# A change to a kernel

A Trainium2 kernel in Tile. Each change is traced through the code before it is run; then its result is given, and at the end why.

## The inputs

From the reference program:

~~~python
kernel_name = 'mk_decoder_postln_d2_seqx_r4_b2f78e'
~~~

The reference program's inputs, by name, type and shape:

~~~text
x: float32 [4, 1024, 256]
ctx_1024: float32 [4, 154, 256]
mask_BxS2_bk0: bool [4, 154]
L0_attn_w_in: float32 [768, 256]
L0_attn_b_in: float32 [768]
L0_attn_w_out: float32 [256, 256]
L0_attn_b_out: float32 [256]
L0_xattn_Wq: float32 [1024, 256]
L0_xattn_bq: float32 [1024]
L0_xattn_Wk: float32 [1024, 256]
L0_xattn_bk: float32 [1024]
L0_xattn_Wv: float32 [1024, 256]
L0_xattn_bv: float32 [1024]
L0_xattn_Wo: float32 [256, 1024]
L0_xattn_bo: float32 [256]
L0_ffn_w1: float32 [1024, 256]
L0_ffn_conv_w: float32 [1024, 1, 3]
L0_ffn_conv_b: float32 [1024]
L0_ffn_w2: float32 [256, 1024]
L1_attn_W_query: float32 [256, 256]
L1_attn_W_key: float32 [256, 256]
L1_attn_W_value: float32 [256, 256]
L1_xattn_Wq: float32 [256, 256]
L1_xattn_bq: float32 [256]
L1_xattn_Wkv: float32 [256, 512]
L1_xattn_bkv: float32 [512]
L1_xattn_Wo: float32 [256, 256]
L1_xattn_bo: float32 [256]
L1_ffn_W_r: float32 [256, 256]
L1_ffn_W_k: float32 [256, 256]
L1_ffn_W_v: float32 [256, 256]
L1_ffn_mu_r: float32 [256]
L1_ffn_mu_k: float32 [256]
~~~

## The kernel

This version passes the check below. Parts that the changes do not touch are left out, as marked.

~~~python
from contextlib import ExitStack
import concourse.bass as bass
import concourse.tile as tile
from concourse import mybir
from concourse.masks import make_causal_mask, make_identity
from concourse._compat import with_exitstack
F32 = mybir.dt.float32
BF16 = mybir.dt.bfloat16
U8 = mybir.dt.uint8
AF = mybir.ActivationFunctionType
ALU = mybir.AluOpType
AX = mybir.AxisListType
PSUM = bass.MemoryType.PSUM
P = 128
NB = 4
S = 1024
E = 256
LK = 154
NC = S // P
# ... lines 20 to 24 left out
def decoder_kernel(ctx: ExitStack, tc: tile.TileContext, a: dict, out: bass.AP):
    nc = tc.nc
    ctx.enter_context(nc.allow_non_contiguous_dma(reason="small strided parameter loads"))
    const = ctx.enter_context(tc.tile_pool(name="const", bufs=1))
    xpool = ctx.enter_context(tc.tile_pool(name="x", bufs=1))
# ... lines 30 to 32 left out
    xwpool = second_weights.enter_context(tc.tile_pool(name="xw", bufs=1))
# ... lines 34 to 46 left out
        return load(src.partition_broadcast(P), [P, src.shape[0]], tag, pool=pool)
    xs = []
# ... lines 49 to 53 left out
    for b in range(NB):
        xs.append(xpool.tile([P, NC, E], F32, tag=f"x{b}", name=f"x{b}"))
# ... lines 56 to 66 left out
    l0x_bq = load(a["L0_xattn_bq"], [P, 8], "xbq", pool=xwpool)
    l0x_bk = load(a["L0_xattn_bk"], [P, 8], "xbk", pool=xwpool)
    l0x_bv = load(a["L0_xattn_bv"], [P, 8], "xbv", pool=xwpool)
    l0x_bo = load_bcast("L0_xattn_bo", "xbo", xwpool)
    ident = const.tile([P, P], F32, tag="ident", name="ident")
# ... lines 72 to 82 left out
    ctxT = const.tile([P, NB, 2, LK], F32, tag="ctxT", name="ctxT")
    for b in range(NB):
        nc.scalar.dma_start(
            out=ctxT[:, b, :, :], in_=a["ctxT"][b].rearrange("(e p) k -> p e k", p=P)
        )
    def layernorm(b, dst=None, c0=0, n=NC, scalar=False):
        xb = xs[b][:, c0 : c0 + n, :]
        st = small.tile([P, NC, nc.vector.BN_STATS_DIM], F32, tag="bnst", name="bnst", bufs=2)
        mv = small.tile([P, NC, nc.vector.BN_AGGR_DIM], F32, tag="bnmv", name="bnmv", bufs=2)
        for c in range(n):
            nc.vector.bn_stats(st[:, c, :], xb[:, c, :])
            nc.vector.bn_aggr(mv[:, c, :], st[:, c, :])
        ve = small.tile([P, NC], F32, tag="ve", name="ve", bufs=2)
        nc.vector.tensor_scalar(ve[:, :n], mv[:, :n, 1], EPS, None, ALU.add)
        rstd = small.tile([P, NC], F32, tag="rstd", name="rstd", bufs=2)
        nc.gpsimd.tensor_tensor(rstd[:, :n], ve[:, :n], neghalf[:, :n], ALU.pow)
        o = xb if dst is None else dst
        if scalar:
            nmr = small.tile([P, NC], F32, tag="nmr", name="nmr", bufs=2)
            nc.vector.scalar_tensor_tensor(nmr[:, :n], mv[:, :n, 0], -1.0, rstd[:, :n], ALU.mult, ALU.mult)
        for c in range(n):
            if scalar:
                nc.scalar.activation(
                    o[:, c, :], xb[:, c, :], AF.Identity, bias=nmr[:, c : c + 1], scale=rstd[:, c : c + 1]
                )
            else:
                nc.vector.tensor_scalar(
                    o[:, c, :], xb[:, c, :], mv[:, c, 0:1], rstd[:, c : c + 1], ALU.subtract, ALU.mult
                )
    def self_attention(wk, pss, psa):
        def pe(ins):
            tc.keep_in_program_order(ins)
        def mm(o, l, r, start, stop):
            pe(nc.tensor.matmul(o, l, r, start=start, stop=stop))
        def bank():
            return pss.tile([P, 512], F32, tag="s", name="s")
        bq4 = wk.tile([P, 2], F32, tag="bq4", name="bq4", bufs=1)
        nc.vector.tensor_scalar(bq4, l0a_bq, 0.25, None, ALU.mult)
# ... lines 121 to 124 left out
        nc.vector.tensor_reduce(
            row16, ident.rearrange("p (g r) -> p g r", g=4)[:, :, 16], AX.X, ALU.add
        )
        kpads, qpads = [], []
        for i in range(3):
            kp = wk.tile([P, S], F32, tag=f"kp{i}", name=f"kp{i}", bufs=1)
            nc.vector.memset(kp, 0.0)
            nc.vector.tensor_scalar(kp, kp, row16, None, ALU.add)
# ... lines 133 to 137 left out
        vts, nmps, nmts = [], [], []
        for i in range(2):
            vt = wk.tile([P, NC, H, 32], F32, tag=f"v{i}", name=f"v{i}", bufs=1)
            nc.gpsimd.memset(vt, 0.0)
            nc.gpsimd.memset(vt[:, :, :, 16:17], 1.0)
            vts.append(vt)
            nmp = wk.tile([P, 4, NC, 3], F32, tag=f"nmp{i}", name=f"nmp{i}", bufs=1)
            nc.gpsimd.memset(nmp, -3.0e38)
            nmps.append(nmp)
            nmt = wk.tile([P, NC, 4, 32], F32, tag=f"nmt{i}", name=f"nmt{i}", bufs=1)
            nc.gpsimd.memset(nmt, 0.0)
            nmts.append(nmt)
        bo2 = wk.tile([P, E], F32, tag="bo2", name="bo2", bufs=1)
        t = bank()
        for e in range(2):
            bvb = wk.tile([P, P], F32, tag="bvb", name="bvb", bufs=1)
            nc.vector.tensor_scalar(bvb, ones, l0a_bv[:, e : e + 1], None, ALU.mult)
            mm(t[:, :E], bvb, l0a_wo[:, e, :], e == 0, e == 1)
        nc.vector.tensor_tensor(bo2, t[:, :E], l0a_bo, ALU.add)
        events = []
        def at(when, f, *args):
            events.append((when, len(events), f, args))
        xTs, ons, sts, qss, pts, accs, ots = {}, {}, {}, {}, {}, {}, {}
        def x_transposed(b, e, q):
            if (e, q) == (0, 0):
                xTs[b] = wk.tile([P, 2, S], F32, tag="xT", name="xT", bufs=1)
            t = bank()
            for j in range(4):
                pe(nc.tensor.transpose(
                    t[:, j * P : (j + 1) * P], xs[b][:, 4 * q + j, e * P : (e + 1) * P], ident
                ))
            (nc.vector.tensor_copy, nc.scalar.copy)[e](xTs[b][:, e, q * 512 : (q + 1) * 512], t)
        def later_x(b):
            pe(load_x(b))
        def values(b, i):
            t = bank()
            for j in range(2):
                c = 2 * i + j
                for e in range(2):
                    mm(
                        t[:, j * E : (j + 1) * E],
                        xTs[b][:, e, c * P : (c + 1) * P],
                        l0a_w[:, e, 2 * E :],
                        e == 0,
                        e == 1,
                    )
            (nc.vector.tensor_copy, nc.scalar.copy)[i % 2](
                vts[b % 2][:, 2 * i : 2 * i + 2, :, 0:16],
                t.rearrange("p (c h d) -> p c h d", c=2, h=H),
            )
        def projected(kind, i, q):
# ... lines 189 to 192 left out
            t = bank()
            for e in range(2):
                mm(
                    t,
                    l0a_w[:, e, w0 + h * P : w0 + (h + 1) * P],
                    xTs[b][:, e, q * 512 : (q + 1) * 512],
# ... lines 199 to 220 left out
        def a_unit(s, u, pair):
            t = [bank() for _ in range(2)]
            qt, kt, nmp = qpads[s % 2], kpads[s % 3], nmps[s % 2]
            rows = [slice(64 * pair + 32 * g, 64 * pair + 32 * g + 32) for g in range(2)]
            rounds = []
            if u < 7:
                for qc, k0, n, c0 in a_units[u]:
                    rounds.append([
                        (
                            t[g][:, c0 : c0 + n], qt[rows[g], qc * P : (qc + 1) * P],
                            kt[rows[g], k0 : k0 + n], True, True,
# ... lines 232 to 234 left out
                def after():
                    for g in range(2):
                        for qc, k0, n, c0 in a_units[u]:
                            i = 2 if k0 else 1
                            nc.vector.tensor_reduce(
                                nmp[:, 2 * pair + g, qc, i : i + 1], t[g][:, c0 : c0 + n], AX.X, ALU.max
                            )
            else:
                q0 = 4 * (u - 7)
                for j in range(4):
                    cols = slice((q0 + j) * P, (q0 + j + 1) * P)
                    rounds.append([
                        (t[g][:, j * P : (j + 1) * P], qt[rows[g], cols], kt[rows[g], cols], j == 0, False)
# ... lines 248 to 258 left out
        def shifted_queries(s):
# ... lines 260 to 264 left out
            for q in range(2):
                t = bank()
                for j in range(4):
                    pe(nc.tensor.transpose(
                        t[:, j * P : (j + 1) * P], nmt[:, 4 * q + j, :, :].rearrange("p g r -> p (g r)"), ident
                    ))
                cols = slice(q * 512, (q + 1) * 512)
                nc.vector.tensor_tensor(qs[:, cols], t, qpads[s % 2][:, cols], ALU.add)
# ... lines 273 to 275 left out
        def width(qh, kc):
            return 512 - P * max(0, kc - 4 * qh)
        def b_unit(s, i, pair):
            qh, pieces = b_sets[i]
            t = [bank() for _ in range(2)]
            kt, qt = kpads[s % 3], qss[s]
            rows = [slice(64 * pair + 32 * g, 64 * pair + 32 * g + 32) for g in range(2)]
            total = sum(width(qh, kc) for kc, _ in pieces)
            rounds = []
            for kc, c0 in pieces:
                n = width(qh, kc)
                rounds.append([
                    (
                        t[g][:, c0 : c0 + n], kt[rows[g], kc * P : (kc + 1) * P],
                        qt[rows[g], (qh + 1) * 512 - n : (qh + 1) * 512], True, True,
# ... lines 291 to 293 left out
            def after():
# ... lines 295 to 297 left out
                for c0 in [c0 for kc, c0 in pieces if kc >= 4 * qh]:
                    v = p[:, :, c0 : c0 + P]
# ... lines 300 to 303 left out
                pts[s, i, pair] = p
            return rounds, after
        def together(*units):
            made = [f(*args) for f, *args in units]
            for r in range(max(len(rounds) for rounds, _ in made)):
                for rounds, _ in made:
# ... lines 310 to 312 left out
            for _, after in reversed(made):
                after()
        def weighted(s, i):
            b, t4 = divmod(s, 4)
            qh, pieces = b_sets[i]
            first, last = i in (0, 3), i in (2, 9)
            if first:
                accs[s, qh] = psa.tile([P, 512], F32, tag="o", name="acc")
            acc = accs[s, qh]
            p2 = [pts.pop((s, i, pair)) for pair in range(2)]
            for kc, c0 in pieces:
                n = width(qh, kc)
                for g in range(4):
                    mm(
                        acc[32 * g : 32 * g + 32, 512 - n : 512],
                        vts[b % 2][:, kc, 4 * t4 + g, :],
                        p2[g // 2][:, g % 2, c0 : c0 + n],
                        first,
                        last,
                    )
            if last:
                if qh == 0:
                    ots[s] = wk.tile([P, S], F32, tag="ot", name="ot")
                nc.scalar.copy(ots[s][:, qh * 512 : (qh + 1) * 512], acc)
        def normalised(s, i):
            b, t4 = divmod(s, 4)
            if t4 == 0 and i == 0:
                ons[b] = wk.tile([P, NC, E], F32, tag="on", name="on", bufs=1)
            ot = ots[s]
            c0 = 4 * i
            on = ons[b][:, :, t4 * 64 : (t4 + 1) * 64].rearrange("p c (g d) -> p c g d", g=4)
            t = bank()
            for j in range(4):
                c = c0 + j
                pe(nc.tensor.transpose(t[:, j * P : (j + 1) * P], ot[:, c * P : (c + 1) * P], ident))
# ... lines 348 to 350 left out
            nc.vector.tensor_tensor(
                on[:, c0 : c0 + 4],
                v[:, :, :, 0:16],
                rs.unsqueeze(3).to_broadcast([P, 4, 4, 16]),
                ALU.mult,
            )
        def turned_back(b, e, q):
            if (e, q) == (0, 0):
                ots[b, "n"] = wk.tile([P, 2, S], F32, tag="onT", name="onT", bufs=1)
            t = bank()
            for j in range(4):
                pe(nc.tensor.transpose(
                    t[:, j * P : (j + 1) * P], ons[b][:, 4 * q + j, e * P : (e + 1) * P], ident
                ))
            nc.scalar.copy(ots[b, "n"][:, e, q * 512 : (q + 1) * 512], t)
        def out_projected(b, i):
            onT = ots[b, "n"]
            t = bank()
# ... lines 369 to 379 left out
            nc.vector.tensor_tensor(
                y, t.rearrange("p (c n) -> p c n", c=2), bo2.unsqueeze(1).to_broadcast([P, 2, E]), ALU.add
            )
            xb = xs[b][:, 2 * i : 2 * i + 2, :]
            nc.vector.scalar_tensor_tensor(xb, y, 0.0, xb, ALU.max, ALU.add)
            nc.vector.scalar_tensor_tensor(xb, y, 0.0, xb, ALU.min, ALU.add)
# ... lines 386 to 388 left out
        for b in range(NB):
            t0 = 4 * b * T
            for i in range(4):
                q, e = divmod(i, 2)
                if b:
                    at(t0 - 2 * T + (3.5, 7.5, 9.5, 11.5)[i], x_transposed, b, e, q)
                else:
                    at(-60 + i + q, x_transposed, b, e, q)
                at(t0 + (i // 2 - 1) * T + (3.5, 7.5)[i % 2], values, b, i)
                at(t0 + 5 * T + 3.5 + 4 * i, turned_back, b, e, q)
                at(t0 + (i // 2 + 7) * T + (11.5, 15.5)[i % 2] if b < 3 else t0 + 6 * T + i, out_projected, b, i)
        for i in range(2 * NB):
# ... lines 401 to 411 left out
        for s in range(4 * NB):
# ... lines 413 to 417 left out
            for i in range(10):
                at((s + 1) * T + (2 * i + 4.5 if i < 8 else 20.1 + 0.3 * (i - 8)), weighted, s, i)
        for s in range(4 * NB + 1):
            for j in range(18):
                units = []
                if s < 4 * NB:
                    units.append((a_unit, s, (7, 8, 0, 1, 2, 3, 4, 5, 6)[j // 2], 1 - j % 2))
                if s > 0:
                    units.append((b_unit, s - 1, j // 2, j % 2))
                at(s * T + 1 + j, together, *units)
            if s > 0:
                at(s * T + 19, together, *[(b_unit, s - 1, 9, pair) for pair in range(2)])
        for _, _, f, args in sorted(events, key=lambda e: e[:2]):
            f(*args)
    with (
        tc.tile_pool(name="l0a", bufs=2) as wk,
        tc.tile_pool(name="ps_l0a", bufs=7, space=PSUM) as pss,
        tc.tile_pool(name="ps_l0o", bufs=1, space=PSUM) as psa,
    ):
        self_attention(wk, pss, psa)
    first_weights.close()
    more_weights = ExitStack()
    xwpool = more_weights.enter_context(tc.tile_pool(name="xw2", bufs=1))
    l0x_wq = load_kxn("L0_xattn_wq", "xw0", xwpool)
    l0x_wv = load_kxn("L0_xattn_wv", "xw2", xwpool)
    l0x_wo = load_kxn("L0_xattn_wo", "xw3", xwpool)
    quantised = {}
    for name, c in (("L0_ffn_w1", 2), ("L0_ffn_w2", 8)):
        quantised[name] = (
# ... lines 447 to 459 stand in the diff
        for i in range(5):
            p = wk.tile([P, 4 * P + 4 * KR], F32, tag=f"p{i}", name=f"p{i}", bufs=1)
            nc.gpsimd.memset(p, 0.0)
            ps.append(p)
        for i in range(2):
            vr = wk.tile([P, 4, P], F32, tag=f"vr{i}", name=f"vr{i}", bufs=1)
            nc.gpsimd.memset(vr, 0.0)
# ... lines 467 to 478 stand in the diff
        xTs, kts, vts, qts, pts, prs, ots, rss = {}, {}, {}, {}, {}, {}, {}, {}
        def weight_quant(name):
            w = wk.tile([P, 2048], F32, tag="wf", name="wf", bufs=1)
            src = a[name].rearrange("(c p) n -> p c n", p=P)
# ... lines 483 to 489 stand in the diff
            sc = small.tile([P, 1], F32, tag="wsc", name="wsc")
            nc.vector.reciprocal(sc, mean)
# ... lines 492 to 506 stand in the diff
            if i == 0:
                kts[b] = wk.tile([P, 8, LK], F32, tag="kt", name="kt")
            t = slot()
            for j in range(4):
                t8 = 4 * i + j
                o = t[:, j // 2, (j % 2) * 256 : (j % 2) * 256 + LK]
                for e in range(2):
                    mm(o, l0x_wk[:, e, t8 * P : (t8 + 1) * P], ctxT[:, b, e, :], e == 0, e == 1)
            nc.vector.tensor_tensor(
                kts[b][:, 4 * i : 4 * i + 4, :],
                t.rearrange("p a (c n) -> p (a c) n", c=2)[:, :, :LK],
# ... lines 518 to 561 stand in the diff
            for i in range(2):
                for g in range(2):
                    rows = slice(64 * g, 64 * g + 64)
                    mm(t[:, g, i, :], qts[s][rows, i, j * P : (j + 1) * P], kts[b][rows, 2 * t4 + i, :], True, True)
            nmx = small.tile([P, 2, 2], F32, tag="nmx", name="nmx")
            ssum = small.tile([P, 2, 2], F32, tag="ssum", name="ssum")
            rs = small.tile([P, 2, 2], F32, tag="rs", name="rs")
            nc.vector.tensor_reduce(nmx.rearrange("p i g -> p g i"), t, AX.X, ALU.max, negate=True)
            u = wk.tile([P, 4, LK], F32, tag="u", name="u", bufs=3)
            for i in range(2):
                for g in range(2):
                    nc.scalar.activation(
                        u[:, 2 * i + g, :], t[:, g, i, :], AF.Exp,
                        bias=nmx[:, i, g : g + 1], accum_out=ssum[:, i, g : g + 1],
                    )
            nc.vector.reciprocal(rs, ssum)
            p = ps[(4 * s + j) % 5]
            rs = rs.rearrange("p i g -> p (i g)")
            for h in range(4):
                nc.gpsimd.tensor_scalar(
                    p[:, h * P : (h + 1) * P], u[:, h, :P], rs[:, h : h + 1], 1.0, ALU.mult, ALU.mult
                )
            nc.gpsimd.tensor_tensor(
                p[:, 4 * P :].rearrange("p (h n) -> p h n", h=4)[:, :, :LR],
                u[:, :, P:],
                rs.unsqueeze(2).to_broadcast([P, 4, LR]),
                ALU.mult,
            )
        def turned(s, j):
            if j == 0:
# ... lines 592 to 663 stand in the diff
    mid_weights = ExitStack()
    mpool = mid_weights.enter_context(tc.tile_pool(name="w3", bufs=1))
    cw = load(a["L0_ffn_conv_w"], [P, 8, 3], "cw", pool=mpool)
    cb = load(a["L0_ffn_conv_b"], [P, 8], "cb", pool=mpool)
    l1a_wqT = load_kxn("L1_attn_W_query", "aw1", mpool)
    l1a_wkT = load_kxn("L1_attn_W_key", "aw2", mpool)
    l1a_wv = load_kxn("L1_attn_W_value", "aw3", mpool)
    l1x_w = load_kxn("L1_xattn_wqkv", "qkv")
    l1x_bq = load(a["L1_xattn_bq"], [P, 4], "bq")
    l1x_bk = load(a["L1_xattn_bk"], [P, 4], "bk")
    l1x_bv = load(a["L1_xattn_bv"], [P, 2], "bv")
    l1x_wo = load_kxn("L1_xattn_wo", "wo")
    l1x_bo = load_bcast("L1_xattn_bo", "bo")
    wr = load_kxn("L1_ffn_W_r", "fw1")
    wkk = load_kxn("L1_ffn_W_k", "fw2")
    wv = load_kxn("L1_ffn_W_v", "fw3")
    mus = load(a["L1_ffn_mu"], [P, 2, 2], "mus")
    def feed_forward_and_attention(wk, pss, pst, psf):
        def pe(ins):
            tc.keep_in_program_order(ins)
        def mm(o, l, r, start, stop):
            pe(nc.tensor.matmul(o, l, r, start=start, stop=stop))
        def slot():
            return pss.tile([P, 2, 512], F32, tag="s", name="s")
        def bank():
            return pst.tile([P, 512], F32, tag="t", name="t")
# ... lines 690 to 700 left out
        def at(when, f, *args):
            events.append((when, len(events), f, args))
        scs, dqs, sc2s, dq2s, xqTs, rows, gts, ams, gqs = {}, {}, {}, {}, {}, {}, {}, {}, {}
        def act_scales(amax, wmean):
            am = small.tile([P, NC], F32, tag="am", name="am", bufs=2)
            nc.vector.tensor_scalar(am, amax, 1e-5, None, ALU.max)
            sc = small.tile([P, NC], F32, tag="sc", name="sc", bufs=4)
            nc.vector.reciprocal(sc, am)
            nc.vector.tensor_scalar(sc, sc, 127.0, None, ALU.mult)
            dq = small.tile([P, NC], F32, tag="dq", name="dq", bufs=4)
            nc.vector.tensor_scalar(dq, am, wmean, 1.0 / 127.0, ALU.mult, ALU.mult)
            return sc, dq
        def token_scales(b):
            amax = small.tile([P, NC], F32, tag="amax", name="amax", bufs=2)
            nc.vector.tensor_reduce(amax, xs[b], AX.X, ALU.max, apply_absolute_value=True)
            scs[b], dqs[b] = act_scales(amax, w1m)
        def quantised_x(b, q):
            if q == 0:
                xqTs[b] = wk.tile([P, 2, S], BF16, tag="xqT", name="xqT", bufs=1)
            ts = [fbank(BF16) for _ in range(2)]
            xr = wk.tile([P, 4, E], F32, tag="xr", name="xr", bufs=1)
            nc.vector.tensor_tensor(
                xr, xs[b][:, 4 * q : 4 * q + 4, :],
                scs[b][:, 4 * q : 4 * q + 4].unsqueeze(2).to_broadcast([P, 4, E]), ALU.mult,
            )
            xq = wk.tile([P, 4, E], BF16, tag="xq", name="xq", bufs=1)
            nc.vector.tensor_scalar(xq, xr, RND, RND, ALU.add, ALU.subtract)
# ... lines 728 to 730 left out
            for e in range(2):
                nc.scalar.copy(xqTs[b][:, e, q * 512 : (q + 1) * 512], ts[e])
        def token_rows(b, kind, tag, q):
            if q == 0:
                rows[b, tag] = wk.tile([P, S], F32, tag=tag, name=tag, bufs=1)
            t = fbank()
            vals = kind[b]
            for j in range(4):
                c = 4 * q + j
                pe(nc.tensor.transpose(
                    t[:, j * P : (j + 1) * P], vals[:, c : c + 1].to_broadcast([P, P]), ident
                ))
            nc.scalar.copy(rows[b, tag][:, q * 512 : (q + 1) * 512], t)
        def hidden(b, hc):
# ... lines 745 to 748 left out
            for q in range(2):
                t = fbank()
                cols = slice(q * 512, (q + 1) * 512)
                for e in range(2):
                    mm(t, w1q[:, e, hc * P : (hc + 1) * P], xqTs[b][:, e, cols], e == 0, e == 1)
                nc.vector.tensor_tensor(
                    ht[:, 1 + q * 512 : 1 + (q + 1) * 512], t, rows[b, "dq"][:, cols], ALU.mult
# ... lines 756 to 760 left out
            nc.vector.scalar_tensor_tensor(g, ht[:, 0:S], cw[:, hc, 0:1], g, ALU.mult, ALU.add)
            nc.vector.scalar_tensor_tensor(g, ht[:, 2 : S + 2], cw[:, hc, 2:3], g, ALU.mult, ALU.add)
# ... lines 763 to 770 left out
        def hidden_scales(b, q):
            if q == 0:
                scs[b, "a"] = small.tile([P, NC], F32, tag="amax2", name="amax2", bufs=2)
            t = fbank()
            for j in range(4):
                c = 4 * q + j
                pe(nc.tensor.transpose(t[:, j * P : (j + 1) * P], ams[b][:, c * P : (c + 1) * P], ident))
# ... lines 778 to 782 left out
        def quantised_hidden(b, hc):
# ... lines 784 to 786 left out
            nc.vector.tensor_tensor(g, g, rows[b, "sc"], ALU.mult)
            nc.vector.tensor_scalar(gqs[b][:, hc, :], g, RND, RND, ALU.add, ALU.subtract)
        def fed_forward(b, k):
# ... lines 790 to 797 left out
            for i in range(2):
                c = 2 * k + i
                xb = xs[b][:, c, :]
                nc.vector.scalar_tensor_tensor(
                    xb, t[:, i * E : (i + 1) * E], dq2s[b][:, c : c + 1], xb, ALU.mult, ALU.add
# ... lines 803 to 806 left out
        def joined_weight():
            t = slot()
# ... lines 809 to 811 left out
            nc.vector.tensor_scalar(am_w, t[:, :, :E], 0.0625, None, ALU.mult)
        xTs, qts, vts, pts, ptTs = {}, {}, {}, {}, {}
        def x_transposed(b, e):
            if e == 0:
                xTs[b] = wk.tile([P, 2, S], F32, tag="xT", name="xT", bufs=1)
            t = slot()
            for c in range(NC):
                pe(nc.tensor.transpose(
                    t[:, c // 4, (c % 4) * P : (c % 4 + 1) * P], xs[b][:, c, e * P : (e + 1) * P], ident
                ))
            nc.scalar.copy(xTs[b][:, e, :], t.rearrange("p a n -> p (a n)"))
        def queries(b, m):
            if m == 0:
                qts[b] = wk.tile([P, 2, S], F32, tag="qt", name="qt", bufs=1)
            t = slot()
            for q in range(2):
                for e in range(2):
                    mm(
                        t[:, q, :], am_w[:, e, m * P : (m + 1) * P], xTs[b][:, e, q * 512 : (q + 1) * 512],
                        e == 0, e == 1,
                    )
            nc.scalar.copy(qts[b][:, m, :], t.rearrange("p a n -> p (a n)"))
        def values(b, i):
            if i == 0:
                vts[b] = wk.tile([P, NC, E], F32, tag="v", name="v", bufs=1)
            t = slot()
            for j in range(4):
                c = 4 * i + j
                for e in range(2):
                    mm(
                        t[:, j // 2, (j % 2) * E : (j % 2 + 1) * E], xTs[b][:, e, c * P : (c + 1) * P],
                        l1a_wv[:, e, :], e == 0, e == 1,
                    )
            nc.scalar.copy(
                vts[b][:, 4 * i : 4 * i + 4, :], t.rearrange("p a (c n) -> p (a c) n", c=2)
            )
        def scores(b, c):
            t = slot()
            for q in range(2):
                for m in range(2):
                    mm(
                        t[:, q, :], xTs[b][:, m, c * P : (c + 1) * P], qts[b][:, m, q * 512 : (q + 1) * 512],
# ... lines 854 to 863 left out
            pts[b, c] = p, rs
        def turned(b, c):
            p, _ = pts[b, c]
            pt = ptTs[b, c] = wk.tile([P, NC, P], F32, tag="pt", name="pt")
            for q in range(2):
                t = bank()
                for j in range(4):
                    i = 4 * q + j
                    pe(nc.tensor.transpose(t[:, j * P : (j + 1) * P], p[:, i * P : (i + 1) * P], ident))
                nc.scalar.copy(pt[:, 4 * q : 4 * q + 4, :], t.rearrange("p (j n) -> p j n", j=4))
        def weighted(b, c):
            _, rs = pts.pop((b, c))
            pt = ptTs.pop((b, c))
            y = bank()
            for i in range(NC):
                mm(y[:, :E], pt[:, i, :], vts[b][:, i, :], i == 0, i == NC - 1)
            nc.vector.scalar_tensor_tensor(
                xs[b][:, c, :], y[:, :E], rs, xs[b][:, c, :], ALU.mult, ALU.add
            )
            if c % 4 == 3:
                layernorm(b, None, c - 3, 4, True)
        T = 100
        at(T - 5, joined_weight)
        for b in range(NB):
# ... lines 888 to 902 left out
            for e in range(2):
                at(t0 + 1.5 * e, x_transposed, b, e)
                at(t0 + 3 + 4 * e, queries, b, e)
                at(t0 + 11 + 4 * e, values, b, e)
            for c in range(NC):
                at(t0 + 19 + 9 * c, scores, b, c)
                at(t0 + 19 + 9 * c + 11, turned, b, c)
                at(t0 + 19 + 9 * c + 14, weighted, b, c)
        for _, _, f, args in sorted(events, key=lambda e: e[:2]):
            f(*args)
    with (
        tc.tile_pool(name="mid", bufs=2) as wk,
        tc.tile_pool(name="ps_ms", bufs=2, space=PSUM) as pss,
        tc.tile_pool(name="ps_mt", bufs=2, space=PSUM) as pst,
        tc.tile_pool(name="ps_mf", bufs=2, space=PSUM) as psf,
    ):
        feed_forward_and_attention(wk, pss, pst, psf)
    mid_weights.close()
    def cross_attention_and_feed_forward(wk, pss, psa):
        def pe(ins):
            tc.keep_in_program_order(ins)
        def mm(o, l, r, start, stop):
            pe(nc.tensor.matmul(o, l, r, start=start, stop=stop))
        def bank():
            return pss.tile([P, 512], F32, tag="s", name="s")
        LR = LK - P
        KR = 32
        bq4 = wk.tile([P, 4], F32, tag="bq4", name="bq4", bufs=1)
        nc.vector.tensor_scalar(bq4, l1x_bq, 0.25, None, ALU.mult)
# ... lines 932 to 934 left out
        vts, vrs, krs, nmts = [], [], [], []
        for i in range(2):
# ... lines 937 to 939 left out
            vts.append(vt)
            vr = wk.tile([P, 4, P], F32, tag=f"vr{i}", name=f"vr{i}", bufs=1)
            nc.gpsimd.memset(vr, 0.0)
            for g in range(4):
                nc.gpsimd.memset(vr[KR * g : KR * g + LR, :, KR * g + 16 : KR * g + 17], 1.0)
            vrs.append(vr)
# ... lines 946 to 948 left out
            nmt = wk.tile([P, NC, 4, 32], F32, tag=f"nmt{i}", name=f"nmt{i}", bufs=1)
            nc.gpsimd.memset(nmt, 0.0)
            nmts.append(nmt)
        bo2 = wk.tile([P, E], F32, tag="bo2", name="bo2", bufs=1)
        t = bank()
        for e in range(2):
            bvb = wk.tile([P, P], F32, tag="bvb", name="bvb", bufs=1)
            nc.vector.tensor_scalar(bvb, ones, l1x_bv[:, e : e + 1], None, ALU.mult)
            mm(t[:, :E], bvb, l1x_wo[:, e, :], e == 0, e == 1)
        nc.vector.tensor_tensor(bo2, t[:, :E], l1x_bo, ALU.add)
        events = []
        def at(when, f, *args):
            events.append((when, len(events), f, args))
        xTs, bos, mfs, ons, kts, qts, pts, ots = {}, {}, {}, {}, {}, {}, {}, {}
        def mask(b):
# ... lines 964 to 966 left out
            nc.vector.tensor_scalar(mf, m8, NEG, None, ALU.mult)
# ... lines 968 to 972 left out
            nc.vector.tensor_scalar(nan0, nan0, 0.0, None, ALU.mult)
            bos[b] = wk.tile([P, E], F32, tag="bo", name="bo")
            nc.vector.tensor_scalar(bos[b], bo2, nan0, None, ALU.add)
        def x_transposed(b, e, q):
            if (e, q) == (0, 0):
                xTs[b] = wk.tile([P, 2, S], F32, tag="xT", name="xT", bufs=1)
            t = bank()
            for j in range(4):
                pe(nc.tensor.transpose(
                    t[:, j * P : (j + 1) * P], xs[b][:, 4 * q + j, e * P : (e + 1) * P], ident
                ))
            (nc.vector.tensor_copy, nc.scalar.copy)[e](xTs[b][:, e, q * 512 : (q + 1) * 512], t)
        def keys(b, i):
# ... lines 986 to 988 left out
            t = bank()
            for j in range(2):
                t4 = 2 * i + j
                o = t[:, j * 256 : j * 256 + LK]
                w0 = 512 + t4 * P
                for e in range(2):
                    mm(o, l1x_w[:, e, w0 : w0 + P], ctxT[:, b, e, :], e == 0, False)
                mm(o, sel, mfs[b], False, True)
            tiles = slice(2 * i, 2 * i + 2)
            nc.vector.tensor_tensor(
# ... lines 999 to 1001 left out
                ALU.add,
            )
            for g in range(4):
                rows = slice(32 * g, 32 * g + 32)
                nc.gpsimd.tensor_copy(krs[b % 2][rows, tiles, KR * g : KR * g + LR], kt[rows, tiles, P:])
        def values(b):
            t = bank()
            wv = l1x_w[:, :, 1024 : 1024 + E]
            for e in range(2):
                mm(t[:, :E], ctxT[:, b, e, :P], wv[:, e, :], e == 0, e == 1)
            nc.scalar.copy(vts[b % 2][:, :, 0:16], t[:, :E].rearrange("p (h d) -> p h d", h=H))
        def last_values(b):
            t = bank()
            wv = l1x_w[:, :, 1024 : 1024 + E]
            for e in range(2):
                for g in range(4):
                    mm(
                        t[KR * g : KR * g + LR, :64].rearrange("p (t d) -> p t d", d=16),
                        ctxT[:, b, e, P:],
# ... lines 1021 to 1024 left out
            for g in range(4):
                rows = slice(KR * g, KR * g + LR)
# ... lines 1027 to 1030 left out
        def queries(s, q):
            b, t4 = divmod(s, 4)
            if q == 0:
                qts[s] = wk.tile([P, S], F32, tag="qt", name="qt", bufs=3)
            t = bank()
            cols = slice(q * 512, (q + 1) * 512)
            for e in range(2):
                mm(t, l1x_w[:, e, t4 * P : (t4 + 1) * P], xTs[b][:, e, cols], e == 0, e == 1)
            nc.scalar.activation(qts[s][:, cols], t, AF.Identity, bias=bq4[:, t4 : t4 + 1], scale=0.25)
        def highest(s, u):
            b, t4 = divmod(s, 4)
            chunks = range(3 * u, min(3 * u + 3, NC))
            ts = [bank() for _ in range(4)]
            for i, c in enumerate(chunks):
                for g in range(4):
                    rows = slice(32 * g, 32 * g + 32)
# ... lines 1047 to 1057 left out
        def shifted(s, q):
# ... lines 1059 to 1064 left out
            qt = qts[s][:, q * 512 : (q + 1) * 512]
            nc.vector.tensor_tensor(qt, t, qt, ALU.add)
        def main_scores(s, qh):
            b, t4 = divmod(s, 4)
            ts = [bank() for _ in range(4)]
            for g in range(4):
                rows = slice(32 * g, 32 * g + 32)
# ... lines 1072 to 1075 left out
        def last_scores(s, qh):
            b, t4 = divmod(s, 4)
            t = bank()
            mm(t, krs[b % 2][:, t4, :], qts[s][:, qh * 512 : qh * 512 + 512], True, True)
            p = pts[s, qh, 4] = wk.tile([P, 512], F32, tag="pr", name="pr", bufs=3)
            nc.scalar.activation(p, t, AF.Exp)
        def weighted(s, qh):
            b, t4 = divmod(s, 4)
            acc = psa.tile([P, 512], F32, tag="o", name="acc")
            for g in range(4):
                mm(
                    acc[32 * g : 32 * g + 32, :], vts[b % 2][:, 4 * t4 + g, :], pts.pop((s, qh, g)),
                    True, False,
                )
            mm(acc, vrs[b % 2][:, t4, :], pts.pop((s, qh, 4)), False, True)
            if qh == 0:
                ots[s] = wk.tile([P, S], F32, tag="ot", name="ot")
            nc.scalar.copy(ots[s][:, qh * 512 : (qh + 1) * 512], acc)
        def normalised(s, i):
            b, t4 = divmod(s, 4)
            if t4 == 0 and i == 0:
                ons[b] = wk.tile([P, NC, E], F32, tag="on", name="on", bufs=1)
            c0 = 4 * i
# ... lines 1099 to 1112 left out
        def turned(b, e, q):
            if (e, q) == (0, 0):
                ots[b, "n"] = wk.tile([P, 2, S], F32, tag="onT", name="onT", bufs=1)
# ... lines 1116 to 1121 left out
        def out_projected(b, i):
# ... lines 1123 to 1131 left out
            xb = xs[b][:, 2 * i : 2 * i + 2, :]
# ... lines 1133 to 1135 left out
        def biased(b, c):
# ... lines 1137 to 1167 left out
        def fed_forward(b, k):
# ... lines 1169 to 1179 left out
            xb = xs[b][:, 2 * k : 2 * k + 2, :]
            nc.gpsimd.tensor_tensor(xb, xb, th.rearrange("p (c n) -> p c n", c=2), ALU.add)
            if k % 2:
                c0 = 2 * k - 2
# ... lines 1184 to 1225 left out
        for _, _, f, args in sorted(events, key=lambda e: e[:2]):
            f(*args)
    with (
        tc.tile_pool(name="l1x", bufs=2) as wk,
        tc.tile_pool(name="ps_l1x", bufs=7, space=PSUM) as pss,
        tc.tile_pool(name="ps_l1y", bufs=1, space=PSUM) as psa,
# ... lines 1232 to 1296 left out
~~~

## The check

Each version is built for the chip and then run in the instruction-level simulator with its race detector on. The run must end, and the outputs must be finite and agree with the reference within bounds. A version can fail by a data race, a semaphore race, a deadlock, NaN or inf, wrong values, a read of memory that it has not written, or a refusal by the build. The simulator fills memory that was never written with NaN and refuses most reads of bytes that still belong to an earlier tile. Tile gives a tile its slot at its first write; tiles of one tag take their slots in the order in which the code first writes them, while other ready work may be reordered; a deadlock over slots is found when the kernel is built. The race detector takes semaphore waits and drains, with what follows from them, as order. Queue order serves between TensorE's matmuls and transposes, except in the row-tile case below; on another engine it does not order a compute instruction's write after an earlier compute instruction's read, whatever the distance. It also counts as data races, when nothing orders them, two engines on one PSUM bank and 32-partition quadrant, reads included; two matmuls from different row tiles of one tiling mode into one bank and quadrant; and two Pool instructions in which different Q7 cores both read or both write the same 16 partitions, the cores being counted from each operand's start partition. A wait on an engine's compute instruction covers its earlier compute instructions. Most reads of SBUF or PSUM bytes last written under another tensor's name are refused, padding included.

## Change 1, to the kernel above

~~~diff
--- before.py
+++ after.py
@@ -447,13 +447,15 @@
             fpool.tile([P, c, 2048 // c], BF16, tag=name, name=name),
             fpool.tile([P, 1], F32, tag=name + "_mean", name=name + "_mean"),
         )
-    def wide_cross_attention(wk, pss, pst, pso):
+    def wide_cross_attention(wk, pss, pst):
         def pe(ins):
             tc.keep_in_program_order(ins)
         def mm(o, l, r, start, stop):
             pe(nc.tensor.matmul(o, l, r, start=start, stop=stop))
         def slot():
             return pss.tile([P, 2, 512], F32, tag="s", name="s")
+        def bank():
+            return pst.tile([P, 512], F32, tag="t", name="t")
         LR = LK - P
         KR = 32
         ps, vrs = [], []
@@ -467,12 +469,12 @@
             vrs.append(vr)
         bo2 = wk.tile([P, E], F32, tag="bo2", name="bo2", bufs=1)
         def output_bias():
-            t = slot()
+            t = bank()
             for p8 in range(8):
-                bvb = wk.tile([P, P], F32, tag="bvb", name="bvb")
+                bvb = wk.tile([P, P], F32, tag="bvb", name="bvb", bufs=1)
                 nc.vector.tensor_scalar(bvb, ones, l0x_bv[:, p8 : p8 + 1], None, ALU.mult)
-                mm(t[:, 0, :E], bvb, l0x_wo[:, p8, :], p8 == 0, p8 == 7)
-            nc.vector.tensor_tensor(bo2, t[:, 0, :E], l0x_bo, ALU.add)
+                mm(t[:, :E], bvb, l0x_wo[:, p8, :], p8 == 0, p8 == 7)
+            nc.vector.tensor_tensor(bo2, t[:, :E], l0x_bo, ALU.add)
         events = []
         def at(when, f, *args):
             events.append((when, len(events), f, args))
@@ -483,7 +485,7 @@
             nc.sync.dma_start(out=w.rearrange("p (c n) -> p c n", c=src.shape[1]), in_=src)
             asum = small.tile([P, 1], F32, tag="asum", name="asum")
             nc.vector.tensor_reduce(asum, w, AX.X, ALU.add, apply_absolute_value=True)
-            t = pst.tile([P, 512], F32, tag="t", name="t")
+            t = bank()
             pe(nc.tensor.matmul(t[:, 0:1], ones, asum, start=True, stop=True))
             wq, mean = quantised[name]
             nc.vector.tensor_scalar(mean, t[:, 0:1], 1.0 / (P * 2048), 1e-5, ALU.mult, ALU.max)
@@ -492,15 +494,15 @@
             nc.vector.tensor_scalar(w, w, sc, RND, ALU.mult, ALU.add)
             nc.vector.tensor_scalar(w, w, RND, 1.0, ALU.subtract, ALU.min)
             nc.gpsimd.tensor_scalar(wq.rearrange("p c n -> p (c n)"), w, -1.0, 0.0, ALU.max, ALU.add)
-        def x_transposed(b, e):
-            if e == 0:
+        def x_transposed(b, e, q):
+            if (e, q) == (0, 0):
                 xTs[b] = wk.tile([P, 2, S], F32, tag="xT", name="xT")
-            t = slot()
-            for c in range(NC):
+            t = bank()
+            for j in range(4):
                 pe(nc.tensor.transpose(
-                    t[:, c // 4, (c % 4) * P : (c % 4 + 1) * P], xs[b][:, c, e * P : (e + 1) * P], ident
+                    t[:, j * P : (j + 1) * P], xs[b][:, 4 * q + j, e * P : (e + 1) * P], ident
                 ))
-            (nc.vector.tensor_copy, nc.scalar.copy)[e](xTs[b][:, e, :], t.rearrange("p a n -> p (a n)"))
+            (nc.vector.tensor_copy, nc.scalar.copy)[e](xTs[b][:, e, q * 512 : (q + 1) * 512], t)
         def biased(b, c):
             nc.gpsimd.tensor_tensor(xs[b][:, c, :], xs[b][:, c, :], bo2, ALU.add)
         def keys(b, i):
@@ -518,44 +520,37 @@
                 l0x_bk[:, 4 * i : 4 * i + 4].unsqueeze(2).to_broadcast([P, 4, LK]),
                 ALU.add,
             )
-        def values(b):
-            vts[b] = wk.tile([P, 16, 64], F32, tag="v", name="v")
-            t = slot()
-            for n in range(2):
-                for e in range(2):
-                    mm(t[:, n, :], ctxT[:, b, e, :P], l0x_wv[:, e, n * 512 : (n + 1) * 512], e == 0, e == 1)
-            nc.scalar.copy(vts[b].rearrange("p h d -> p (h d)"), t.rearrange("p a n -> p (a n)"))
+        def values(b, n):
+            if n == 0:
+                vts[b] = wk.tile([P, 16, 64], F32, tag="v", name="v")
+            t = bank()
+            for e in range(2):
+                mm(t, ctxT[:, b, e, :P], l0x_wv[:, e, n * 512 : (n + 1) * 512], e == 0, e == 1)
+            nc.scalar.copy(vts[b][:, 8 * n : 8 * n + 8, :].rearrange("p h d -> p (h d)"), t)
         def last_values(b):
-            t = slot()
+            t = bank()
             wv = l0x_wv.rearrange("p e (t g d) -> p e g t d", g=4, d=64)
             for e in range(2):
                 for g in range(4):
                     mm(
-                        t[KR * g : KR * g + LR, 0, :256].rearrange("p (t d) -> p t d", d=64),
+                        t[KR * g : KR * g + LR, :256].rearrange("p (t d) -> p t d", d=64),
                         ctxT[:, b, e, P:], wv[:, e, g], e == 0, e == 1,
                     )
             for g in range(4):
                 rows = slice(KR * g, KR * g + LR)
                 (nc.vector.tensor_copy, nc.scalar.copy)[g % 2](
                     vrs[b % 2][rows, :, 64 * (g % 2) : 64 * (g % 2) + 64],
-                    t[rows, 0, :256].rearrange("p (t d) -> p t d", d=64),
+                    t[rows, :256].rearrange("p (t d) -> p t d", d=64),
                 )
-        def queries(s):
+        def queries(s, i):
             b, qh, t4 = s // 8, s // 4 % 2, s % 4
-            qts[s] = wk.tile([P, 2, 512], F32, tag="qt", name="qt")
-            t = slot()
-            for i in range(2):
-                t8 = 2 * t4 + i
-                for e in range(2):
-                    mm(
-                        t[:, i, :], l0x_wq[:, e, t8 * P : (t8 + 1) * P], xTs[b][:, e, qh * 512 : qh * 512 + 512],
-                        e == 0, e == 1,
-                    )
-            for i in range(2):
-                t8 = 2 * t4 + i
-                nc.vector.tensor_scalar(
-                    qts[s][:, i, :], t[:, i, :], l0x_bq[:, t8 : t8 + 1], 0.125, ALU.add, ALU.mult
-                )
+            if i == 0:
+                qts[s] = wk.tile([P, 2, 512], F32, tag="qt", name="qt")
+            t = bank()
+            t8 = 2 * t4 + i
+            for e in range(2):
+                mm(t, l0x_wq[:, e, t8 * P : (t8 + 1) * P], xTs[b][:, e, qh * 512 : qh * 512 + 512], e == 0, e == 1)
+            nc.vector.tensor_scalar(qts[s][:, i, :], t, l0x_bq[:, t8 : t8 + 1], 0.125, ALU.add, ALU.mult)
         def scores(s, j):
             b, t4 = s // 8, s % 4
             t = slot().rearrange("p g (i n) -> p g i n", i=2)[:, :, :, :LK]
@@ -592,72 +587,64 @@
                 pts[s] = wk.tile([P, 4, 512], F32, tag="pt", name="pt")
                 prs[s] = wk.tile([P, 512], F32, tag="pr", name="pr")
             p = ps[(4 * s + j) % 5]
-            t = pst.tile([P, 512], F32, tag="t", name="t")
+            t = bank()
             for h in range(4):
                 pe(nc.tensor.transpose(t[:, h * P : (h + 1) * P], p[:, h * P : (h + 1) * P], ident))
             nc.vector.tensor_copy(pts[s][:, :, j * P : (j + 1) * P], t.rearrange("p (h n) -> p h n", h=4))
-            t = pst.tile([P, 512], F32, tag="t", name="t")
+            t = bank()
             pe(nc.tensor.transpose(t[:, :P], p[:, 4 * P :], ident))
-            nc.vector.tensor_copy(prs[s][:, j * P : (j + 1) * P], t[:, :P])
-        def weighted(s):
+            nc.scalar.copy(prs[s][:, j * P : (j + 1) * P], t[:, :P])
+        def weighted(s, i):
             b, t4 = s // 8, s % 4
-            pt, pr = pts.pop(s), prs.pop(s)
-            o2 = [pso.tile([P, 512], F32, tag="o", name="o") for _ in range(2)]
-            for i in range(2):
-                for g in range(2):
-                    h = 4 * t4 + 2 * i + g
-                    mm(o2[i][64 * g : 64 * g + 64, :], vts[b][:, h, :], pt[:, 2 * i + g, :], True, False)
-            for i in range(2):
-                rows = slice(64 * i, 64 * i + 64)
-                mm(o2[i], vrs[b % 2][rows, t4, :], pr[rows, :], False, True)
-            for i in range(2):
-                ots[s, i] = wk.tile([P, 512], F32, tag="ot", name="ot", bufs=12)
-                nc.scalar.copy(ots[s, i], o2[i])
+            pt, pr = pts[s], prs[s]
+            o = bank()
+            for g in range(2):
+                mm(o[64 * g : 64 * g + 64, :], vts[b][:, 4 * t4 + 2 * i + g, :], pt[:, 2 * i + g, :], True, False)
+            rows = slice(64 * i, 64 * i + 64)
+            mm(o, vrs[b % 2][rows, t4, :], pr[rows, :], False, True)
+            ots[s, i] = wk.tile([P, 512], F32, tag="ot", name="ot", bufs=15)
+            nc.scalar.copy(ots[s, i], o)
         def out_projected(b, qh, k):
-            t = pso.tile([P, 512], F32, tag="o", name="o")
-            c0 = 4 * qh + 2 * k
-            for c in range(2):
-                for t8 in range(8):
-                    ot = ots[8 * b + 4 * qh + t8 // 2, t8 % 2]
-                    mm(
-                        t[:, c * E : (c + 1) * E], ot[:, (2 * k + c) * P : (2 * k + c + 1) * P],
-                        l0x_wo[:, t8, :], t8 == 0, t8 == 7,
-                    )
-            xb = xs[b][:, c0 : c0 + 2, :]
-            nc.vector.tensor_tensor(xb, t.rearrange("p (c n) -> p c n", c=2), xb, ALU.add)
-            if k == 1:
+            t = bank()
+            c = 4 * qh + k
+            for t8 in range(8):
+                ot = ots[8 * b + 4 * qh + t8 // 2, t8 % 2]
+                mm(t[:, :E], ot[:, k * P : (k + 1) * P], l0x_wo[:, t8, :], t8 == 0, t8 == 7)
+            nc.vector.tensor_tensor(xs[b][:, c, :], t[:, :E], xs[b][:, c, :], ALU.add)
+            if k == 3:
                 layernorm(b, None, 4 * qh, 4)
-        at(3.5, output_bias)
+        at(5.7, output_bias)
         at(36.5, weight_quant, "L0_ffn_w1")
         at(68.5, weight_quant, "L0_ffn_w2")
         for b in range(NB):
             t0 = 32 * b
-            at(t0 - 9.5, x_transposed, b, 0)
-            at(t0 - 8.5, x_transposed, b, 1)
+            for i in range(4):
+                at(t0 - 9.5 + i, x_transposed, b, i % 2, i // 2)
             for c in range(NC):
-                at(t0 + 4 + c, biased, b, c)
-            at(t0 - 7.5, keys, b, 0)
-            at(t0 - 6.5, keys, b, 1)
-            at(t0 - 5.5, values, b)
-            at(t0 - 1.4, last_values, b)
+                at(t0 + 5 + c, biased, b, c)
+            for i in range(2):
+                at(t0 - 5.7 + 2 * i, keys, b, i)
+                at(t0 + 0.5 + i, values, b, i)
+            at(t0 + 2.5, last_values, b)
         for s in range(8 * NB):
-            at(4 * s - 1.6, queries, s)
             for j in range(4):
                 at(4 * s + j, scores, s, j)
                 at(4 * s + j + 2.4, turned, s, j)
-            at(4 * s + 6.7, weighted, s)
+            for i in range(2):
+                at(4 * s - 3.4 + 2 * i, queries, s, i)
+                at(4 * s + 7.6 + 2 * i, weighted, s, i)
             if s % 4 == 3:
-                for k in range(2):
-                    at(4 * s + 8.2 + k, out_projected, s // 8, s // 4 % 2, k)
+                for k in range(4):
+                    last = s == 8 * NB - 1
+                    at(4 * s + (9.7 + k if last else (14.45, 18.45, 22.45, 24.45)[k]), out_projected, s // 8, s // 4 % 2, k)
         for _, _, f, args in sorted(events, key=lambda e: e[:2]):
             f(*args)
     with (
         tc.tile_pool(name="l0x", bufs=2) as wk,
         tc.tile_pool(name="ps_l0x", bufs=2, space=PSUM) as pss,
-        tc.tile_pool(name="ps_l0t", bufs=2, space=PSUM) as pst,
-        tc.tile_pool(name="ps_l0y", bufs=2, space=PSUM) as pso,
+        tc.tile_pool(name="ps_l0t", bufs=4, space=PSUM) as pst,
     ):
-        wide_cross_attention(wk, pss, pst, pso)
+        wide_cross_attention(wk, pss, pst)
     more_weights.close()
     second_weights.close()
     wpool = ctx.enter_context(tc.tile_pool(name="w2", bufs=1))
~~~

### Trace

1. Hunks in order.
 - Signature: `pso` goes; `bank()` is added, one [P,512] F32 tile of tag "t" from `pst`.
 - `output_bias`: its PSUM tile becomes a bank, and `bvb` goes to `bufs=1`.
 - `weight_quant`: uses `bank()` for the same shape and tag.
 - `x_transposed(b, e, q)`: split into four half-bank-pair pieces.
 - `values(b, n)`, `last_values` and `queries(s, i)`: moved from "s" slots to banks, and split (except `last_values`).
 - `turned`: the second copy goes from VectorE to ScalarE.
 - `weighted(s, i)`: one bank per i; `pts`/`prs` are indexed, not popped; "ot" goes from 12 to 15 buffers.
 - `out_projected`: one chunk per call, k = 0..3, with `layernorm` at k == 3.
 - Event times: many are changed.
 - Pools: "ps_l0t" goes from 2 to 4 buffers and "ps_l0y" is removed.

2. PSUM space. "s" is 2 × 4 KiB = 8 KiB and "t" is 4 × 2 KiB = 8 KiB, so 16 KiB per partition in all. The Trainium skill's PSUM page gives 8 banks of 2 KiB, so it fits exactly. Every matmul output is at most 512 fp32 in one bank. SBUF: "ot" grows by 3 × 2 KiB and `bvb` shrinks by one 512-byte buffer, a net 5.5 KiB. The total cannot be formed from the printed lines, so it stays open.

3. `output_bias` accumulates eight matmuls into `t[:, :E]` with `p8 == 0` and `p8 == 7`. With one `bvb` slot, the VectorE write for p8 waits for matmul p8-1. Each matmul needs only its own `bvb`, already written, so the chain runs serially and there is no cycle. The result goes to `bo2` by `nc.vector.tensor_tensor(bo2, t[:, :E], l0x_bo, ALU.add)`. That is the only line that writes `bo2`. It is traced when the event `at(5.7, output_bias)` is reached.

4. Who reads `bo2`? `biased`: `nc.gpsimd.tensor_tensor(xs[b][:, c, :], xs[b][:, c, :], bo2, ALU.add)`. Its event is `at(t0 + 5 + c, biased, b, c)`. For b = 0, t0 = 0, so the times are 5, 6, 7, ..., 12. The loop `for _, _, f, args in sorted(events, key=lambda e: e[:2])` calls in time order, so `biased(0, 0)` at 5 comes before `output_bias` at 5.7. Before the change the pair was 3.5 and 4, in the right order. Could another line write `bo2` earlier? The tile is made by `bo2 = wk.tile([P, E], F32, tag="bo2", name="bo2", bufs=1)` with no write beside it, and every line from there through `biased` is printed. Only `output_bias` writes it, and it is registered once. So the first call to `biased` reads a tile with no write traced before it.

5. Does dependency tracking rescue that read? Tile follows the accesses in the order in which the code makes them. A read traced first cannot depend on a later write; the later write at 5.7 would be ordered after the read. `biased(0, 1)` at 6 is after 5.7 and correct, as are c = 2..7 and b = 1..3 (from 37, 69 and 101). Exactly one call, chunk 0 of batch 0, meets unwritten bytes. The tile also has no slot at that moment, since the slot comes with the first write. Whether the builder objects there or the simulator meets the bytes, the fault is the same: memory of `bo2` that was never written.

6. "ot" slots. Is 15 enough? Tile n is written at 7.6 + 2n (s = n // 2, i = n % 2). Group 0 (n = 0..7) is last read at 12 + 24.45 = 36.45. Tiles written before that: n = 14 at 35.6 is the last, which makes 15 tiles. n = 15 at 37.6 follows the release. Middle: group 1 is released at 28 + 24.45 = 52.45, and n = 23, which needs n = 8's slot, is at 53.6. End: group 6 (s = 24..27) is released at 108 + 24.45 = 132.45; n = 63, which needs n = 48's slot, is at 133.6, and the last `out_projected` pieces start at 124 + 9.7 = 133.7, after it. No deadlock; the count is exact.

7. "pt" and "pr", two slots. `turned(s, 0)` is at 4s + 2.4. `weighted(s-2, 1)` is at 4(s-2) + 9.6 = 4s + 1.6, just earlier. `weighted(s, 0)` at 4s + 7.6 comes after `turned(s, 3)` at 4s + 5.4. Not popping only keeps Python references. This closes.

8. "qt", two slots. `queries(s, 0)` is at 4s - 3.4 and `scores(s-2, 3)` at 4s - 5. Both halves (the second at 4s - 1.4) precede `scores(s, 0)` at 4s. `xTs[b]` is complete at t0 - 6.5, before `queries` at t0 - 3.4. `keys` end at t0 - 3.7, before t0. `values` at t0 + 0.5 and 1.5 and `last_values` at t0 + 2.5 precede `weighted` at t0 + 7.6. `vts` has two slots: batch b-1's last `weighted` at t0 + 5.6 uses the other one. This closes.

9. `weighted` writes bank `o` with two full-K matmuls into columns 64g, then one K = 64 matmul at rows 64i into the whole bank. The start flags of the first two clear different quadrants, and the third accumulates on both. Only one row tile of 64 rows touches each bank in a round; the full-K matmuls are another tiling mode. ScalarE reads `o` after the three. No flag problem shows.

10. `last_values`: the four groups sit in quadrants 0, 32, 64 and 96 with LR = 26. VectorE and ScalarE read different quadrants of one bank, which the skill's PSUM page says does not collide. `turned` on ScalarE reads PSUM and writes SBUF, which is legal. `x_transposed` covers (e, q) = (0,0), (1,0), (0,1), (1,1) through `i % 2, i // 2`, so the tile is made first and all four quarters are filled.

11. `out_projected`: c = 4·qh + k covers chunks 0..7. The last piece is k = 3, and `layernorm(b, None, 4 * qh, 4)` follows it. The first call, at 26.45, comes after every `biased(0, c)`. This closes.

12. Weighing. The slot counts, banks and flags hold, and SBUF growth is unproved. One fault is certain on every schedule: `at(t0 + 5 + c, biased, b, c)` puts `biased(0, 0)` at 5, ahead of `at(5.7, output_bias)`, the sole writer of `bo2`. The forecast is a read of memory that was never written. NaN in `xs[0]` chunk 0 would be the consequence if the read itself were let through.

Verdict before the run: it reads memory that it has not written, or goes out of bounds (chance of passing: 3 in 100).

### Result

The version read memory that it had not written, or went out of bounds.

~~~text
RuntimeError: Attempt to read data for sbuf tensor bo2_7657 (id: 519) accessed memory that's potentially conflicting with
  - v0_155 (line 140, id: 36)
~~~

## Trying a fix

Steps 4 and 5 found this fault. The tensor in the message, `bo2_7657`, is the tile that `biased(0, 0)` reads at 5, before `output_bias` writes it at 5.7. `v0_155`, line 140, is the self-attention `vt` whose earlier bytes lie there.

~~~diff
--- before.py
+++ after.py
@@ -622,5 +622,5 @@
                 at(t0 - 9.5 + i, x_transposed, b, i % 2, i // 2)
             for c in range(NC):
-                at(t0 + 5 + c, biased, b, c)
+                at(t0 + 6 + c, biased, b, c)
             for i in range(2):
                 at(t0 - 5.7 + 2 * i, keys, b, i)
~~~

With `t0 + 6 + c` the first call of `biased` comes at 6, after `output_bias` at 5.7, so the read of `bo2` waits for its writer. The last chunk of a batch moves to `t0 + 13`, still ahead of its first `out_projected` at `t0 + 26.45`. No tile, slot or matmul order changes. The remaining risk is a fault of the change that this read hid, such as a race; the slot counts of the trace make a deadlock unlikely. Chance of passing: 90 in 100.

The patched version passed the check.

The pass confirms the 6-against-5.7 order in the simulator (the patched version was not run on a chip). It cures the fault: each `biased` call is traced after the writer of `bo2`. It gives up one unit of event time for those calls; PSUM bank order stays as change 1 set it. An event time below 5 for `output_bias` would also order the pair; no run tried that.

## Why change 1 failed

The deciding rule is in the check's text: the simulator refuses most reads of bytes that still belong to an earlier tile. A tile's slot comes with its first write, and Tile cannot make a read wait for a write that is traced later. Before the change, 3.5 against 4 protected the pair. A chip would be harmed (not run): leftover bytes, not the bias, could be added to chunk 0 of batch 0.

The trace in hindsight. The forecast was right. Step 4 decided it, with 5 against 5.7 and a single writer; step 5 correctly limited the fault to one call.

Step 12 is false where it says "NaN in `xs[0]` chunk 0 would be the consequence". The bytes were those of the `vt` of `self_attention`, which was filled by `nc.gpsimd.memset(vt, 0.0)`, then ones and values, so the sum would likely be finite and wrong.

The SBUF total left open in step 2 is settled by the patched version, which passed with the same pools and tiles. That pass also bears out the slot counts of steps 6 to 8.

To carry over. When a change retimes events in a sorted schedule, compare, for each part of a tile, the new time of its first write with that of its earliest read over all loop values, here `biased` at b = 0, c = 0, because Tile cannot make a read wait for a write that is traced later.
